# Transformer block: modulated latent attention with rotary keys, then a gated FFN

A Trainium2 kernel in raw Bass, and a series of changes to it. Each change is traced through the code, then its result is given.

The kernel normalises and modulates the input, projects it to latent queries and keys, and then runs eight head groups, one window w per group, each of 36 units over the twelve (query block, key tile) steps in STEPS. In a window PE makes scores, ACT takes exponentials into M.SUM or two M.PR slots, PE multiplies by the values, and the remaining slots are summed into M.SUM, the wide ones by DVE and the narrow ones by Pool. Side work such as row maxima and queries of later groups follows TABLES, with PSUM banks 3 to 7 shared by turn number in TURN. All order between engines comes from counting semaphores: S_.side counts filled banks, S_.free their releases, S_.ad the sums, S_.p the exponentials and S_.pv the value products.

## The inputs

The reference program's inputs, by name, type and shape:

~~~text
L0_attn_x: float32 [1, 1024, 512]
L0_attn_wq_a: float32 [128, 512]
L0_attn_q_a_ln_w: float32 [128]
L0_attn_wq_b: float32 [4096, 128]
L0_attn_wkv_a: float32 [96, 512]
L0_attn_kv_a_ln_w: float32 [32]
L0_attn_wkv_b: float32 [6144, 32]
L0_attn_wo: float32 [512, 4096]
L0_ffn_gate_w: int32 [1376, 512]
L0_ffn_gate_s: float32 [1]
L0_ffn_up_w: int32 [1376, 512]
L0_ffn_up_s: float32 [1]
L0_ffn_down_w: int32 [512, 1376]
L0_ffn_down_s: float32 [1]
L0_c: float32 [1, 512]
L0_wmod: float32 [512, 3072]
~~~

## The kernel

This version passes the check below. Parts that the changes do not touch are left out, as marked.

~~~python
import concourse.bass as bass
from concourse import mybir
from concourse.alu_op_type import AluOpType as ALU
from contextlib import ExitStack
import math
import numpy as np
F32 = mybir.dt.float32
F32R = mybir.dt.float32r
BF16 = mybir.dt.bfloat16
I32 = mybir.dt.int32
ACT = mybir.ActivationFunctionType
AX = mybir.AxisListType
P = 128
S, D, H = 1024, 512, 32
R, L, HALF = 128, 32, 32
NOPE, VD = 64, 128
I = 1376
G, HG = 8, 4
KR = 2 * HALF + L
MASK_ROWS = P - KR - 1
KD = D // P
NS = S // P
QB = 512
NQB = S // QB
NC, IT = I // P, I % P
NCH = NC + 1
EPS_RMS, EPS_LN = 1e-6, 1e-5
FLOOR = 0.25
MASKED = -1e30
STEPS = [(qb, kt) for qb in range(NQB) for kt in range((qb + 1) * QB // P)]
NSTEP = len(STEPS)
ADDS = [s for s in range(NSTEP) if STEPS[s][1] > 0]
NADD = len(ADDS)
ROWS = R + KR + 2 * HALF
KV = R + 2 * HALF
COLUMN_PARTS, ROW_PARTS = [1, 0, 4, 3], [2, 5]
PARTS = [(qt, kt) for qt in range(NS) for kt in range(qt + 1)]
HANDED = (1,)
def is_diagonal(k):
    return PARTS[k][0] == PARTS[k][1]
def mask_levels():
    sizes = [4] * (MASK_ROWS - 3) + [5] * 3
    starts = [sum(sizes[:n]) for n in range(len(sizes))]
    assert sum(sizes) == P - 1
    return list(zip(starts, sizes))
# ... lines 46 to 59 left out
            k[1, row, start + 1 + i:] = 2.0 ** at
    k[1, 0] = 1.0
    return np.concatenate([k, q]).transpose(1, 0, 2)
def softmax_scale():
    m = 0.1 * math.log(128.0) + 1.0
    return (NOPE + 2 * HALF) ** -0.5 * m * m
def width(s):
    qb, kt = STEPS[s]
    return min(QB, (qb + 1) * QB - kt * P)
def add_is_narrow(s):
    return width(s) <= 2 * P
def units_of(s):
    return width(s) // P
def first_tile(s):
    return (STEPS[s][0] + 1) * QB // P - units_of(s)
EXPS = [(s, i, min(2, units_of(s) - i)) for s in range(NSTEP) for i in range(0, units_of(s), 2)]
NEXP = len(EXPS)
FIRST_EXP = [min(e for e in range(NEXP) if EXPS[e][0] == s) for s in range(NSTEP)]
LAST_EXP = [max(e for e in range(NEXP) if EXPS[e][0] == s) for s in range(NSTEP)]
DIAGONALS = [s for s in range(NSTEP) if first_tile(s) == STEPS[s][1]]
UNITS = [(s, i) for s in range(NSTEP) for i in range(units_of(s))]
NUNIT = len(UNITS)
VALUE_LAG, ADD_LAG = 3, 2
HELD = [s for s in range(NSTEP - 1) if units_of(s) == 2]
def due(n, lag, held=()):
    after = [s + 1 if s in held else s for s in range(NSTEP)]
    return [((n - lag) // NUNIT * -1, s) for s in range(NSTEP)
            if UNITS.index((after[s], units_of(after[s]) - 1)) == (n - lag) % NUNIT]
VALUES = [due(n, VALUE_LAG, HELD) for n in range(NUNIT)]
SUMS = [due(n, ADD_LAG) for n in range(NUNIT)]
LATE_VALUES = [s for n in range(NUNIT) for ago, s in VALUES[n] if ago]
LATE_SUMS = [s for n in range(NUNIT) for ago, s in SUMS[n] if ago]
WIDE_ADDS = [s for s in ADDS if not add_is_narrow(s)]
NARROW_ADDS = [s for s in ADDS if add_is_narrow(s)]
def blocks_of(qb):
    return (qb + 1) * QB // P
class Signals:
    def __init__(self, sem):
        self.c, self.crow, self.small, self.rope, self.tables, self.wa = (
            sem("c_loaded"), sem("c_rows_loaded"), sem("small_loaded"), sem("rope_loaded"), sem("tables_loaded"), sem("wa_loaded"))
        self.x = [sem(f"x_tile{st}") for st in range(NS)]
        self.wm = [sem(f"wmod{n}_loaded") for n in range(6)]
        self.w, self.xr, self.wv = sem("weights_loaded"), sem("x_reloaded"), sem("wv_loaded")
# ... lines 103 to 109 left out
        self.tr, self.hi, self.lo = sem("h_turned"), sem("h_high"), sem("h_low")
        self.pj, self.ss, self.rt, self.inv = sem("projected"), sem("squares"), sem("rms_roots"), sem("rms_inverse")
        self.rk, self.vr = sem("key_products"), sem("values_kept")
        self.cr, self.kr, self.t2 = sem("latents_read"), sem("key_made"), sem("latents_turned")
# ... lines 114 to 142 left out
class Memory:
# ... lines 144 to 269 left out
    def take(self, name, shape, dt=F32):
# ... lines 271 to 274 left out
        self.at += (size + 31) // 32 * 32
        assert self.at <= 229344, name
        return self.nc.alloc_sbuf_tensor_at(name, shape, dt, offset=offset)
    def hidden_part(self, hl, b):
        whole = self.Q[:, b, hl].rearrange("p f h q -> p (f h q)")
        lo = whole.shape[1] // 2 if b == 0 else 0
        return whole[:, lo:lo + NCH * P].rearrange("p (c n) -> p c n", n=P)
    def key_parts(self, b):
        return self.key[:, b].rearrange("p (n c) -> p c n", c=3)
    def slot(self, s):
        qb, kt = STEPS[s]
        return self.SUM[qb] if kt == 0 else self.PR[:, ADDS.index(s) % 2]
    def out_of(self, g, qb):
        return self.attn[:, g, qb * QB:(qb + 1) * QB]
STAGE = [
    "p w p", "", "p p",
    "p p", "p", "p p even0 odd0",
    "p p", "p", "lat0 low0 split0 p",
    "den1 p inv1", "", "p p p",
    "p p", "p p", "p",
    "p even1 odd1", "p p", "p p",
    "", "p p", "",
    "p", "p p", "p lat1 low1",
    "", "", "split1 p p p join",
    "", "", "",
    "rows", "", "",
    "norm1", "", "den0 norm0 inv0",
]
def stage_table(w):
    table, part = [], 0
    for names in STAGE:
        entries = []
        for name in names.split():
            kind, half = (name[:-1], int(name[-1])) if name[-1].isdigit() else (name, None)
            if kind == "p":
                entries.append(("part", w + 1, part))
                part += 1
            elif kind in ("join", "rows"):
                entries.append((kind, w + 1))
            elif kind in ("den", "inv", "norm"):
                if w >= half:
                    entries.append((kind, w - half, half))
            elif w < G - 2:
                entries.append((kind, w + 2) if half is None else (kind, w + 2, half))
        table.append(entries)
    assert part == len(PARTS)
    return table
WINDOW_US = 57.0
SLACK = 0.04
def maxima_places(begin, end):
    places = [(begin + (end - begin) * k / len(PARTS), ("part", k), 0.7) for k in range(len(PARTS))]
    return places + [(end + 0.02, ("join",), 1.2), (end + 0.12, ("rows",), 0.3)]
def group_places(g, places):
    return [(place, (name[0], g) + name[1:], 0.0 if name[0] in ("even", "odd") and g in HANDED else busy)
            for place, name, busy in places]
def last_table():
    w = G - 1
    places = group_places(w, [(0.06 + 0.1 * m, ("fold", m), 1.3) for m in range(G)])
    places += group_places(w, [(0.3 + 0.3 * n, ("gate", n), 2.5) for n in range(2)])
    places += group_places(w, [(0.84 + 0.06 * st, ("high", st), 0.0) for st in range(2)])
    places += group_places(w, [(0.40 + 0.10 * d, ("mod", 2, d), 0.6) for d in range(KD)])
    places += [(0.15, ("den", w - 1, 1), 0.7), (0.16, ("inv", w - 1, 1), 0.8), (0.24, ("norm", w - 1, 1), 0.0)]
    places += [(0.42, ("den", w, 0), 0.7), (0.43, ("inv", w, 0), 0.8), (0.50, ("norm", w, 0), 0.0)]
    places.sort(key=lambda x: x[0])
    table = []
    free = 0.0
    for n in range(NUNIT):
        place = (n + 1) / NUNIT
        for ago, s in SUMS[n]:
            if s in WIDE_ADDS:
                free = max(free, place) + (HG * width(s) / 960 + 0.07) / WINDOW_US
        names = []
        while places and (n == NUNIT - 1 or max(places[0][0], free - SLACK) <= place):
            _, name, busy = places.pop(0)
            names.append(name)
            free = max(free, place) + busy / WINDOW_US
        table.append(names)
    for n in range(NUNIT):
        for name in [x for x in table[n] if x[0] == "den"]:
            inverse = ("inv",) + name[1:]
            for names in table:
                if inverse in names:
                    names.remove(inverse)
            table[n].remove(name)
            m = min(m for m in range(n, NUNIT) if VALUES[m])
            table[m] = [name] + table[m] + [inverse]
    return table
TABLES = [stage_table(w) for w in range(G - 1)] + [last_table()]
FIRST_FOLDS = [("w", 0)]
FIRST_QUERIES = [[(kind, 0, hf) for kind in ("even", "odd", "lat", "low", "split")] for hf in range(2)]
FIRST_QUERIES[1].remove(("low", 0, 1))
FIRST_QUERIES[1].insert(3, ("w", 1))
MOD_STEPS = [("modstep", 0, n, k) for n in range(2) for k in range(KD)]
INPUT_STEPS = {2: FIRST_FOLDS, NS - 3: FIRST_QUERIES[0][0:2], NS - 2: FIRST_QUERIES[0][2:5],
               NS - 1: [("rest", 0, 0)] + MOD_STEPS[0:1], NS: MOD_STEPS[1:2]}
FIRST_MAXIMA = MOD_STEPS[2:3]
MOD_PIECES = dict(zip((6, 12, 17, 21, 25), ([step] for step in MOD_STEPS[3:])))
MOD_PIECES.update({8: [("modrow", 0, 0)], 30: [("modrow", 0, 1)]})
LOW_PIECES = {0: [("low", 0, 1)], 14: [("low", 1, 0)], len(PARTS) - 1: [("lat", 1, 1)]}
HANDED_PIECES = {3: [("even", 1, 0)], 7: [("odd", 1, 0)], 11: [("lat", 1, 0), ("sum", 1, 0)], 14: [("split", 1, 0)],
                 22: [("even", 1, 1)], 26: [("odd", 1, 1)], 29: [("sum", 1, 1)]}
for key in [key for _, key, _ in sorted(group_places(0, maxima_places(0.0, 0.9)), key=lambda x: x[0])]:
    FIRST_MAXIMA.append(key)
    if key[0] == "part":
        FIRST_MAXIMA += HANDED_PIECES.get(key[2], []) + MOD_PIECES.get(key[2], []) + LOW_PIECES.get(key[2], [])
FIRST_MAXIMA.insert(FIRST_MAXIMA.index(("join", 0)) + 1, ("low", 1, 1))
FIRST_MAXIMA.append(("split", 1, 1))
BANKED = ("w", "even", "odd", "lat", "part", "rows", "den", "fold")
RINGS = ((5, 6, 7), (3, 4, 5, 6, 7))
FIRST_BANK = 3
def side_turns():
    order = sum(INPUT_STEPS.values(), []) + FIRST_QUERIES[1] + FIRST_MAXIMA
    for w in range(G):
        for names in TABLES[w]:
            order += names
    order.append(("den", G - 1, 1))
    return {key: n for n, key in enumerate(key for key in order if key[0] in BANKED)}
TURN = side_turns()
DEN0 = {w: TURN[("den", w, 0)] for w in range(G)}
DEN1 = {w: TURN[("den", w, 1)] for w in range(G)}
def side_banks():
    last, banks = {}, []
# ... lines 397 to 402 left out
BANKS = side_banks()
def bank_of(turn):
    return BANKS[turn]
def uses(bank, turn):
    return BANKS[:turn].count(bank)
def latent_bank(st):
    return 4 if st < NS - 1 else 2
def out_bank(st):
    return bank_of(len(TURN) + st % 2)
def freed(key):
    return uses(bank_of(TURN[key]), TURN[key]) + 1
def sp_program(nc, t, out, M, S_):
    sp = nc.sync
    def wait_free(engine, key):
        engine.wait_ge(S_.free[bank_of(TURN[key]) - FIRST_BANK], freed(key))
    def load_columns(n):
        sp.dma_start(M.mod_c[n], t["wmod_c"][n]).then_inc(S_.wm[n], 16)
    def load_rows(n):
        sp.wait_ge(S_.mc, n + 1)
        sp.dma_start(M.mod_r[n], t["wmod_r"][n]).then_inc(S_.wm[4 + n], 16)
    def load_weights(g):
        if g > 0:
            sp.wait_ge(S_.wl, g)
        sp.dma_start(M.WP[:], t["wq_pe"][g]).then_inc(S_.w, 16)
        sp.dma_start(M.WN[:].rearrange("p h r -> p (h r)"), t["wq_nope"][g]).then_inc(S_.w, 16)
        sp.dma_start(M.WK[:].rearrange("p h r -> p (h r)"), t["wk"][g]).then_inc(S_.w, 16)
    def send_queries(g, hf):
        cols = slice(hf * QB, hf * QB + QB)
        sp.wait_ge(S_.tl, 2 * g + hf + 1)
        if g > 1:
            sp.wait_ge(S_.sc, NEXP * (g - 2) + (FIRST_EXP[4] if hf == 0 else NEXP))
        for h in range(HG):
            sp.dma_start(M.Q[0:KR, g % 2, :, hf, h, :].bitcast(F32),
                         M.TQ[h * L:(h + 1) * L, :, :, cols].bitcast(F32)).then_inc(S_.q[hf][h], 16)
    def send_first(hf, hl):
# ... lines 438 to 441 left out
        else:
            sp.wait_ge(S_.tl, hf + 1)
            wait_free(sp, ("lat", 0, hf))
        for h in range(HG):
            sp.dma_start(M.Q[0:KR, 0, hl, hf, h, :].bitcast(F32),
                         M.TQ[h * L:(h + 1) * L, :, hl, cols].bitcast(F32)).then_inc(
                             S_.q[hf][h] if hl == 0 else S_.qr[hf], 16)
    def send_maxima(g):
        wait_free(sp, ("rows", g))
        if g == 0:
            sp.wait_ge(S_.mk, 64)
# ... lines 453 to 456 left out
    def send_mask_rows(kind, dst, done):
        n = dst.shape[1] // P
        sp.dma_start(dst.rearrange("p (n q) -> p n q", q=P).bitcast(F32),
                     M.mask_made[KR:P, kind, :].bitcast(F32).unsqueeze(1).broadcast_to([P - KR, n, P])).then_inc(done, 16)
    def copy_mask_rows(hl):
        sp.dma_start(M.Q[KR:P, 1, hl].rearrange("p f h q -> p (f h q)").bitcast(F32),
                     M.Q[KR:P, 0, hl].rearrange("p f h q -> p (f h q)").bitcast(F32)).then_inc(S_.mq[hl], 16)
    def load_wo(m):
        if m >= 2:
            sp.wait_ge(S_.side, TURN[("fold", G - 1, m - 2)] + 1)
        sp.dma_start(M.WO[m % 2], t["wo"][m].rearrange("p (h d) -> p h d", h=HG)).then_inc(S_.wo[m % 2], 16)
    def load_gates(ch):
        b, m = ch % 2, P if ch < NC else IT
        for k, name in ((0, "gate_w"), (1, "up_w")):
            sp.dma_start(M.WI[:, b, k, :, 0:m], t[name][:, :, ch * P:ch * P + m]).then_inc(S_.fw[b], 16)
    def load_down(ch):
        b, m = ch % 2, P if ch < NC else IT
        sp.dma_start(M.DI[0:m, b, :], t["down_w"][ch * P:ch * P + m, :]).then_inc(S_.fd[b], 16)
# ... lines 475 to 543 left out
    for half in range(2):
        cols = slice(half * D // 2, (half + 1) * D // 2)
        sp.wait_ge(S_.oh, half + 1)
        sp.dma_start(out[(NS - 1) * P:NS * P, cols], M.OT[:, 1, cols]).then_inc(S_.st[1], 16)
    sp.wait_ge(S_.nd, 16 * G)
    sp.wait_ge(S_.st[0], 16 * NS // 2)
    sp.wait_ge(S_.st[1], 16 * (NS // 2 + 1))
def pe_program(nc, M, PS, S_):
# ... lines 552 to 560 left out
    def shift_projected():
        pe.wait_ge(S_.wa, 16)
        pe.wait_ge(S_.tw, 1)
        for k in range(KD):
            ins = pe.matmul(PS[:, 5, 0:ROWS], M.twice[:, k, :], M.WA[:, k, :], start=(k == 0), stop=(k == KD - 1))
        ins.then_inc(S_.m, 1)
# ... lines 567 to 596 left out
    def turn_latents(st):
# ... lines 598 to 603 left out
        pe.transpose(half[:, 0:P], M.qn[:, b, :], M.ident[:])
        pe.transpose(half[0:KR, P:2 * P], M.key[:, b, :], M.ident[:]).then_inc(S_.t2, 1)
    def side_bank(turn):
        bank = bank_of(turn)
        if uses(bank, turn) > 0:
            pe.wait_ge(S_.free[bank - FIRST_BANK], uses(bank, turn))
        return PS[:, bank, :]
    def fold_nope(g):
        bank = side_bank(TURN[("w", g)])
        pe.wait_ge(S_.w, 48 * (g + 1))
        for n in range(HG // 2):
            ins = pe.matmul(bank[:, 2 * n * L:2 * (n + 1) * L], M.WN[:, n, :], M.WK[:, n, :], start=True, stop=True)
        ins.then_inc(S_.side, 1)
    def project_queries(kind, g, hf):
        block = ("even", "odd", "lat").index(kind)
        cols = slice(hf * 512, hf * 512 + 512)
        bank = side_bank(TURN[(kind, g, hf)])
# ... lines 621 to 626 left out
    def maxima_part(g, k):
        qt, kt = PARTS[k]
        f, rows = qt // 4, P if is_diagonal(k) else KR
        bank = side_bank(TURN[("part", g, k)])
        if kt == 0 and qt % 4 == 0:
            for h in range(HG):
                pe.wait_ge(S_.q[f][h], 16 * (g + 1))
        if k == 0 and g == 0:
            pe.wait_ge(S_.mk, 64)
        if k == 0 and g == 1:
            pe.wait_ge(S_.mq[0], 16)
        pe.matmul(bank, M.KH[0:rows, kt * P:(kt + 1) * P], M.Q[0:rows, g % 2, 0, f, :, qt % 4 * P:(qt % 4 + 1) * P],
                  start=True, stop=True).then_inc(S_.side, 1)
    def maxima_rows(g):
        bank = side_bank(TURN[("rows", g)])
        pe.wait_ge(S_.nm, 2 * g + 2)
        pe.transpose(bank[:, 0:P], M.NMj[:].rearrange("p f h n s -> p (f h n s)"), M.ident[:]).then_inc(S_.side, 1)
    def denominator(w, qb):
        bank = side_bank((DEN0, DEN1)[qb][w])
        pe.wait_ge(S_.ad, NADD * w + (3 if qb == 0 else NADD))
        for h in range(HG):
            ins = pe.matmul(bank[h * L:(h + 1) * L, :], M.ones[:], M.SUM[qb][:, h, :], start=True, stop=True)
        ins.then_inc(S_.side, 1)
    def fold_values(m):
        bank = side_bank(TURN[("fold", G - 1, m)])
        pe.wait_ge(S_.wv, 16)
        pe.wait_ge(S_.wo[m % 2], 16 * (m // 2 + 1))
# ... lines 654 to 656 left out
    def side(key):
        kind, g = key[0:2]
        if kind == "w":
            fold_nope(g)
        elif kind in ("even", "odd", "lat"):
            project_queries(kind, g, key[2])
        elif kind == "part":
            maxima_part(g, key[2])
        elif kind == "rows":
            maxima_rows(g)
        elif kind == "den":
            denominator(g, key[2])
        elif kind == "modstep":
            mod_rows(key[2], key[3])
        elif kind == "fold":
            fold_values(key[2])
    def keep_busy(bank, times):
        for _ in range(times):
            pe.matmul(PS[:, bank, :], M.identb[:], M.identb[:].unsqueeze(1).broadcast_to([P, HG, P]), start=True, stop=True)
# ... lines 676 to 701 left out
    def values(w, s):
        qb, kt = STEPS[s]
        wd = width(s)
        pe.wait_ge(S_.p, NEXP * w + LAST_EXP[s] + 1)
        if kt == 0 and 2 * w + qb > 0:
            pe.wait_ge(S_.o, 2 * w + qb)
# ... lines 708 to 741 left out
    for bank in RINGS[1][:2]:
        pe.wait_ge(S_.free[bank - FIRST_BANK], uses(bank, len(TURN)))
    for hf in range(2):
        pe.wait_ge(S_.qr[hf], 16 * HG)
# ... lines 746 to 775 left out
    for bank in RINGS[0]:
        pe.wait_ge(S_.free[bank - FIRST_BANK], uses(bank, len(TURN) - 1))
    for n, s in enumerate(LATE_VALUES):
        product_term(0, n)
# ... lines 780 to 783 left out
    denominator(G - 1, 1)
    pe.wait_ge(S_.p, NEXP * G)
    for st in range(1, NS):
        for n in range(1 if st == 1 else 0, 3):
# ... lines 788 to 822 left out
    for bank in RINGS[0]:
        pe.wait_ge(S_.free[bank - FIRST_BANK], uses(bank, len(TURN)))
    gate_or_up(1, 0, 0)
    gate_or_up(1, 0, 1)
# ... lines 827 to 840 left out
def act_program(nc, t, M, PS, S_):
# ... lines 842 to 847 left out
    def root(st):
        act.wait_ge(S_.mv, 2 * st + 2)
        act.activation(M.rstd[:, st:st + 1], M.mv[:, st, 1:2], ACT.Sqrt, bias=M.eps[:, 1:2]).then_inc(S_.sq, 1)
    def weights_modulated():
        act.wait_ge(S_.wa, 16)
        act.wait_ge(S_.mc, 1)
        for k in range(KD):
            ins = act.activation(M.WAH[:, k, :], M.WA[:, k, :], ACT.Copy, scale=M.mod_col[:, 0, k:k + 1])
        ins.then_inc(S_.wah, 1)
    def normalise_input(st):
        act.wait_ge(S_.rs, 2 * st + 2)
        act.activation(M.x[:, st, :], M.x[:, st, :], ACT.Identity, scale=M.rstd[:, st:st + 1],
                       bias=M.shift[:, st:st + 1]).then_inc(S_.xn, 1)
    def h_high(st):
        act.wait_ge(S_.tr, st + 1)
        act.activation(M.hH[:, st].rearrange("p k n -> p (k n)"), PS[:, st % 2, :], ACT.Copy).then_inc(S_.hi, 1)
# ... lines 864 to 875 left out
    def latents_high(st):
# ... lines 877 to 880 left out
        act.activation(M.QNH[:, cols], half[:, 0:P], ACT.Copy)
        act.activation(M.KH[0:KR, cols], half[0:KR, P:2 * P], ACT.Copy).then_inc(S_.qh, 1)
    def weights_high(g):
        turn = TURN[("w", g)]
# ... lines 885 to 896 left out
    def queries_copied(kind, g, hf):
        turn = TURN[(kind, g, hf)]
        act.wait_ge(S_.side, turn + 1)
        act.wait_ge(S_.tl, 2 * g + hf - (1 if (g, hf) == (1, 0) else 0))
        act.activation(M.RT[:, ("even", "odd").index(kind), :], PS[:, bank_of(turn), :], ACT.Copy).then_inc(
            S_.free[bank_of(turn) - FIRST_BANK], 1)
    def latent_high(g, hf):
# ... lines 904 to 912 left out
    def gate_copied(key):
        act.wait_ge(S_.gp, key[2] + 1)
        act.activation((M.gate_a, M.gate_b)[key[2]][:], PS[:, key[2], :], ACT.Copy).then_inc(S_.gcp, 1)
# ... lines 916 to 924 left out
    def side(key):
        if key[0] == "w":
            weights_high(key[1])
        elif key[0] in ("even", "odd") and key[1] in HANDED:
            queries_copied(key[0], key[1], key[2])
        elif key[0] == "lat":
            latent_high(key[1], key[2])
        elif key[0] == "modrow":
            gate_copied(key)
        elif key[0] == "split":
            split_high(key[1], key[2])
        elif key[0] == "high":
            attn_high(key[2])
    def attn_high(st):
        act.wait_ge(S_.no, 2 * (G - 1) + st * P // QB + 1)
        if st == 0:
            act.wait_ge(S_.side, TURN[("fold", G - 1, G - 1)] + 1)
        if st >= 2:
            act.wait_ge(S_.y, st - 1)
        act.activation(M.AH[:, st % 2], M.attn[:, :, st * P:(st + 1) * P], ACT.Copy).then_inc(S_.ah, 1)
    def exponentials(w, e):
# ... lines 946 to 952 left out
        elif i == 0:
            j = ADDS.index(s)
            before = NSTEP * w + ADDS[j - 2] - (NSTEP if j < 2 else 0)
            if before > 0:
                act.wait_ge(S_.pv, before + 1)
                act.wait_ge(S_.ad, NADD * w + j - 1)
        banks = PS[:, 2 * (turn % 2):2 * (turn % 2) + n, :].rearrange("p u (h q) -> p u h q", q=P)
        tiles = M.slot(s)[:, :, i * P:(i + n) * P].rearrange("p h (u q) -> p u h q", q=P)
        act.activation(tiles, banks, ACT.Exp).then_inc(S_.p, 1)
    def empty(w, qb):
        act.wait_ge(S_.pv, NSTEP * w + (4 if qb == 0 else NSTEP))
        act.activation(M.out_of(w, qb), PS[:, 4, :], ACT.Copy).then_inc(S_.o, 1)
# ... lines 965 to 1000 left out
    def root2(st):
        b = st % 2
        act.wait_ge(S_.mv2, 2 * st + 2)
        act.activation(M.rstd[:, b:b + 1], M.mv[:, b, 1:2], ACT.Sqrt, bias=M.eps[:, 1:2]).then_inc(S_.sq2, 1)
# ... lines 1005 to 1013 left out
    def chunk_high(ch):
        b, m = ch % 2, P if ch < NC else IT
        act.wait_ge(S_.fw[b], 32 * (ch // 2 + 1))
        if ch >= 2:
            act.wait_ge(S_.fu, ch - 1)
        act.activation(M.FH[b][:, :, :, 0:m], M.WI[:, b, :, :, 0:m], ACT.Copy).then_inc(S_.fh, 1)
    act.wait_ge(S_.pv, NSTEP * G)
    act.wait_ge(S_.ad, NADD * G)
    act.activation(M.rstd[:, 2:3], M.eps[:, 1:2], ACT.Sqrt)
    for st in range(NS - 1):
# ... lines 1024 to 1030 left out
    def down_high(ch):
        m = P if ch < NC else IT
        act.wait_ge(S_.fd[ch % 2], 16 * (ch // 2 + 1))
        act.activation(M.DH[0:m, ch, :], M.DI[0:m, ch % 2, :], ACT.Copy).then_inc(S_.fdh, 1)
# ... lines 1035 to 1073 left out
def dve_program(nc, M, PS, S_):
    dve = nc.vector
    def moments(st):
        dve.wait_ge(S_.x[st], 16)
        dve.bn_stats(M.stats[:, st, :], M.x[:, st, :]).then_inc(S_.mv, 1)
        dve.wait_ge(S_.mv, 2 * st + 1)
        dve.bn_aggr(M.mv[:, st, :], M.stats[:, st, :]).then_inc(S_.mv, 1)
    def inverse_root(st):
        dve.wait_ge(S_.sq, st + 1)
        dve.reciprocal(M.rstd[:, st:st + 1], M.rstd[:, st:st + 1]).then_inc(S_.rs, 1)
        dve.wait_ge(S_.rs, 2 * st + 1)
        dve.tensor_scalar(M.shift[:, st:st + 1], M.mv[:, st, 0:1], M.rstd[:, st:st + 1], -1.0, ALU.mult,
                          ALU.mult).then_inc(S_.rs, 1)
    def mod_column(n, d):
        return dve.tensor_tensor_reduce(out=M.mod_c[n][:, d, :], in0=M.mod_c[n][:, d, :], in1=M.c_rows[:], scale=1.0,
                                        scalar=1.0 if n % 2 == 0 else 0.0, op0=ALU.mult, op1=ALU.add,
                                        accum_out=M.mod_col[:, n, d:d + 1])
    def mod_first(n):
        dve.wait_ge(S_.silur, 1)
        dve.wait_ge(S_.wm[n], 16)
        for d in range(KD):
            ins = mod_column(n, d)
        ins.then_inc(S_.mc, 1)
    def shift_twice():
        dve.wait_ge(S_.mc, 2)
        dve.wait_ge(S_.one, 2)
        dve.tensor_copy(M.twice[:, :, 0:L + 1:L], M.mod_col[:, 1, :].unsqueeze(2).broadcast_to([P, KD, 2])).then_inc(S_.tw, 1)
    def mod_late(n, d):
        dve.wait_ge(S_.wm[n], 16)
        mod_column(n, d).then_inc(S_.mc, 1)
    def weights_rest():
        dve.wait_ge(S_.wah, 1)
        for k in range(KD):
            ins = dve.scalar_tensor_tensor(out=M.WAL[:, k, :], in0=M.WA[:, k, :], scalar=M.mod_col[:, 0, k:k + 1],
                                           in1=M.WAH[:, k, :].bitcast(F32), op0=ALU.mult, op1=ALU.subtract)
        ins.then_inc(S_.wal, 1)
    def shift_split():
# ... lines 1111 to 1113 left out
        low = M.bias[L:L + 1, :]
        dve.tensor_tensor(low, PS[L:L + 1, 5, 0:ROWS], low.bitcast(F32), ALU.subtract).then_inc(S_.bias, 1)
    def h_low(st):
        dve.wait_ge(S_.hi, st + 1)
        dve.tensor_tensor(M.hL[st].rearrange("p k n -> p (k n)"), PS[:, st % 2, :],
                          M.hH[:, st].rearrange("p k n -> p (k n)").bitcast(F32), ALU.subtract).then_inc(S_.lo, 1)
    def scale(st):
        b = st % 2
        bank = PS[:, 2 + b, :]
        dve.wait_ge(S_.rt, st + 1)
        dve.reciprocal(M.rms[:, b, :], M.rms[:, b, :]).then_inc(S_.inv, 1)
        if st >= 2:
            dve.wait_ge(S_.t2, st - 1)
# ... lines 1127 to 1129 left out
        dve.tensor_tensor(M.rot[:, b, 1, :], bank[:, KV + L:ROWS], M.rope_k[:, st, 1, :], ALU.mult).then_inc(S_.rk, 1)
        dve.wait_ge(S_.inv, st + 1)
        dve.tensor_scalar(M.qn[:, b, :], bank[:, 0:R], M.rms[:, b, 0:1], None, ALU.mult)
        dve.scalar_tensor_tensor(out=M.key_parts(b)[:, 2], in0=bank[:, KV:KV + L], scalar=M.rms[:, b, 1:2],
                                 in1=M.lnkv[:], op0=ALU.mult, op1=ALU.mult).then_inc(S_.cr, 1)
    def latents_low(st):
# ... lines 1136 to 1140 left out
        dve.tensor_tensor(M.KL[0:KR, cols], half[0:KR, P:2 * P], M.KH[0:KR, cols].bitcast(F32),
                          ALU.subtract).then_inc(S_.ql, 1)
    def even(g, hf):
        turn = TURN[("even", g, hf)]
        cols = slice(hf * 512, hf * 512 + 512)
        half = 2 * g + hf
        dve.wait_ge(S_.side, turn + 1)
        if half > 1:
            dve.wait_ge(S_.tl, half)
        rt = M.RT2 if half == 1 else M.RT
        dve.tensor_tensor(rt[:, 0, :], PS[:, bank_of(turn), :], M.cos[:, cols], ALU.mult)
        dve.tensor_tensor(rt[:, 3, :], PS[:, bank_of(turn), :], M.sin[:, cols], ALU.mult).then_inc(S_.free[bank_of(turn) - FIRST_BANK], 1)
    def odd(g, hf):
        turn = TURN[("odd", g, hf)]
        cols = slice(hf * 512, hf * 512 + 512)
        dve.wait_ge(S_.side, turn + 1)
# ... lines 1157 to 1159 left out
        if (g, hf) == (0, 0):
            for kind in ("even", "odd"):
                dve.wait_ge(S_.free[bank_of(TURN[(kind, g, hf)]) - FIRST_BANK], freed((kind, g, hf)))
            dve.tensor_tensor(rt[:, 0, :], rt[:, 0, :], rt[:, 1, :], ALU.subtract).then_inc(S_.re, 1)
            dve.tensor_tensor(rt[:, 3, :], rt[:, 2, :], rt[:, 3, :], ALU.add).then_inc(S_.re, 1)
    def latent(g, hf):
        turn = TURN[("lat", g, hf)]
        cols = slice(hf * 512, hf * 512 + 512)
        dve.wait_ge(S_.lh, 2 * g + hf + 1)
        dve.tensor_tensor(M.TQ[:, 2, 1, cols], PS[:, bank_of(turn), :], M.TQ[:, 2, 0, cols].bitcast(F32),
                          ALU.subtract).then_inc(S_.free[bank_of(turn) - FIRST_BANK], 1)
    def part_reduced(g, k):
        qt, kt = PARTS[k]
        turn = TURN[("part", g, k)]
        if k == 0 and g == 0:
            dve.wait_ge(S_.mask, 2)
        dve.wait_ge(S_.side, turn + 1)
        dve.tensor_reduce(M.MX[:, kt, qt // 4, :, qt % 4, :],
                          PS[:, bank_of(turn), :].rearrange("p (h s q) -> p h s q", h=HG, q=L), axis=AX.X, op=ALU.max,
                          apply_transpose=True).then_inc(S_.free[bank_of(turn) - FIRST_BANK], 1)
    def join(g):
        last = ("part", g, len(PARTS) - 1)
        dve.wait_ge(S_.free[bank_of(TURN[last]) - FIRST_BANK], freed(last))
        if g > 0:
            dve.wait_ge(S_.side, TURN[("rows", g - 1)] + 1)
        for f in range(2):
            dve.tensor_reduce(M.NMj[:, f].rearrange("p h n s -> p (h n s)"),
                              M.MX[:, 0:NS // 2 * (f + 1), f].rearrange("p k h n s -> p (h n s) k"), axis=AX.X,
                              op=ALU.max).then_inc(S_.nm, 1)
    def rows_reduced(g):
        turn = TURN[("rows", g)]
        dve.wait_ge(S_.side, turn + 1)
        if g > 0:
# ... lines 1193 to 1201 left out
    def invert(w, qb):
        half = 2 * w + qb
        dve.wait_ge(S_.free[bank_of((DEN0, DEN1)[qb][w]) - FIRST_BANK], freed(("den", w, qb)))
        dve.reciprocal(M.inverse[:], M.RD[:].rearrange("p (n l) -> p n l", l=L)[:, :, 0]).then_inc(S_.rd, 1)
        dve.wait_ge(S_.rd, 2 * half + 1)
        dve.transpose(M.RD[:].rearrange("p (n l) -> p n l", l=L),
                      M.inverse[:].unsqueeze(2).broadcast_to([P, QB // L, L])).then_inc(S_.rd, 1)
    def fold_copied(m):
        turn = TURN[("fold", G - 1, m)]
        dve.wait_ge(S_.side, turn + 1)
        if m == 0:
            dve.wait_ge(S_.sc, NEXP * (G - 1))
        dve.tensor_copy(M.MH[:, m, :], PS[:, bank_of(turn), :]).then_inc(S_.mh, 1)
        dve.wait_ge(S_.mh, m + 1)
        dve.tensor_tensor(M.ML[:, m, :], PS[:, bank_of(turn), :], M.MH[:, m, :].bitcast(F32),
                          ALU.subtract).then_inc(S_.free[bank_of(turn) - FIRST_BANK], 1)
    def floor_gate(n):
        gate = (M.gate_a, M.gate_b)[n]
        size, twice = M.floor[:, 0, :], M.floor[:, 1, :]
        dve.scalar_tensor_tensor(out=size, in0=gate[:], scalar=-1.0, in1=gate[:], op0=ALU.mult, op1=ALU.max).then_inc(S_.gt, 1)
        dve.tensor_scalar(twice, gate[:], 0.0, 2.0, ALU.is_ge, ALU.mult).then_inc(S_.gt, 1)
        dve.wait_ge(S_.gt, 4 * n + 2)
        dve.tensor_scalar(size, size, FLOOR, None, ALU.max).then_inc(S_.gt, 1)
        dve.wait_ge(S_.gt, 4 * n + 3)
        dve.scalar_tensor_tensor(out=gate[:], in0=twice, scalar=-1.0, in1=size, op0=ALU.add, op1=ALU.mult).then_inc(S_.gt, 1)
        dve.wait_ge(S_.gt, 4 * n + 4)
    def side(key):
        kind, g = key[0:2]
        if kind == "even" and g not in HANDED:
            even(g, key[2])
        elif kind == "odd" and g not in HANDED:
            odd(g, key[2])
        elif kind == "low":
            latent(g, key[2])
        elif kind == "part":
            part_reduced(g, key[2])
        elif kind == "rows":
            rows_reduced(g)
        elif kind == "join":
            join(g)
        elif kind == "mod":
            mod_late(key[2], key[3])
        elif kind == "den":
            sums_copied(g, key[2])
        elif kind == "inv":
            invert(g, key[2])
        elif kind == "fold":
            fold_copied(key[2])
        elif kind == "gate":
            floor_gate(key[2])
    def add(w, s):
        qb, kt = STEPS[s]
        wd = width(s)
        j = ADDS.index(s)
        dve.wait_ge(S_.p, NEXP * w + LAST_EXP[s] + 1)
        if kt == 1:
            dve.wait_ge(S_.pv, NSTEP * w + s)
        if NADD * w + j > 0:
            dve.wait_ge(S_.ad, NADD * w + j)
        sums = M.SUM[qb][:, :, QB - wd:QB]
        dve.tensor_tensor(sums, sums, M.slot(s)[:, :, 0:wd], ALU.add).then_inc(S_.ad, 1)
    dve.wait_ge(S_.const, 5)
    dve.wait_ge(S_.silu, 1)
    for k in range(KD):
        ins = dve.tensor_scalar(M.scb[:, k, :].rearrange("p (n l) -> p n l", l=L),
                                M.ones[:].unsqueeze(1).broadcast_to([P, P // L, L]), M.silu_c[:, k:k + 1], None, ALU.mult)
    ins.then_inc(S_.scb, 1)
    mod_first(0)
    moments(0)
    inverse_root(0)
# ... lines 1272 to 1281 left out
    for st in range(NS + 1):
# ... lines 1283 to 1297 left out
        if st == 1:
            dve.tensor_scalar(M.lnq[:], M.lnq[:], softmax_scale(), None, ALU.mult).then_inc(S_.lnq, 1)
        if st == NS - 3:
            dve.wait_ge(S_.tables, 32)
        for key in INPUT_STEPS.get(st, ()):
            side(key)
    for key in FIRST_QUERIES[1] + FIRST_MAXIMA:
        side(key)
    for w in range(G):
        for n in range(NUNIT):
            for ago, s in SUMS[n]:
                if ago <= w and s in WIDE_ADDS:
                    add(w - ago, s)
            for name in TABLES[w][n]:
                side(name)
    for s in LATE_SUMS:
        if s in WIDE_ADDS:
            add(G - 1, s)
    def attn_low(st):
        dve.wait_ge(S_.ah, st + 1)
        dve.tensor_tensor(M.AL[:, st % 2], M.attn[:, :, st * P:(st + 1) * P], M.AH[:, st % 2].bitcast(F32),
                          ALU.subtract).then_inc(S_.al, 1)
    def gated(st):
        b = st % 2
        dve.wait_ge(S_.y, st + 1)
        if st >= 2:
            dve.wait_ge(S_.yg, st - 1)
# ... lines 1325 to 1338 left out
    def h2_high(st):
        dve.wait_ge(S_.full2, st + 1)
        dve.tensor_copy(M.h2H[:, :, st * P:(st + 1) * P], M.full2[:, st % 2]).then_inc(S_.hi2, 1)
    def chunk_low(ch):
        b, m = ch % 2, P if ch < NC else IT
        dve.wait_ge(S_.fh, ch + 1)
        dve.tensor_tensor(M.FL[b][:, :, :, 0:m], M.WI[:, b, :, :, 0:m], M.FH[b][:, :, :, 0:m].bitcast(F32),
                          ALU.subtract).then_inc(S_.fl, 1)
# ... lines 1347 to 1368 left out
    def down_low(ch):
        m = P if ch < NC else IT
        dve.wait_ge(S_.fdh, ch + 1)
        dve.tensor_tensor(M.DL[0:m, ch, :], M.DI[0:m, ch % 2, :], M.DH[0:m, ch, :].bitcast(F32),
                          ALU.subtract).then_inc(S_.fdl, 1)
# ... lines 1374 to 1414 left out
    for half in range(2):
        cols = slice(half * D // 2, (half + 1) * D // 2)
        dve.wait_ge(S_.yr2, NS + half)
        dve.tensor_tensor(M.OT[:, 1, cols], M.x1[:, NS - 1, cols], M.Y2[:, 1, cols], ALU.add).then_inc(S_.oh, 1)
def pool_program(nc, M, S_):
    pool = nc.gpsimd
# ... lines 1421 to 1441 left out
    def keys(st):
# ... lines 1443 to 1445 left out
        if st >= 2:
            pool.wait_ge(S_.t2, st - 1)
        pool.tensor_tensor(M.key_parts(b)[:, 0:2], rot[:, 0], rot[:, 1], ALU.add).then_inc(S_.kr, 1)
        pool.wait_ge(S_.cr, st + 1)
        pool.tensor_copy(M.V[:, st, :], M.key_parts(b)[:, 2]).then_inc(S_.vr, 1)
    def weights_low(g):
        pool.wait_ge(S_.wh, g + 1)
        pool.tensor_tensor(M.WL[:], M.WF[:], M.WH[:].bitcast(F32), ALU.subtract).then_inc(S_.wl, 1)
    def rotate(g, hf):
        for kind in ("even", "odd"):
            pool.wait_ge(S_.free[bank_of(TURN[(kind, g, hf)]) - FIRST_BANK], freed((kind, g, hf)))
        rt = M.RT2 if (g, hf) == (0, 1) else M.RT
        pool.tensor_tensor(rt[:, 0, :], rt[:, 0, :], rt[:, 1, :], ALU.subtract).then_inc(S_.re, 1)
        pool.tensor_tensor(rt[:, 3, :], rt[:, 2, :], rt[:, 3, :], ALU.add).then_inc(S_.re, 1)
    def rotate_even(g, hf):
        cols = slice(hf * 512, hf * 512 + 512)
        half = 2 * (g - 1) + hf
        pool.wait_ge(S_.free[bank_of(TURN[("even", g, hf)]) - FIRST_BANK], freed(("even", g, hf)))
        pool.tensor_tensor(M.RT[:, 3, :], M.RT[:, 0, :], M.sin[:, cols], ALU.mult).then_inc(S_.rp, 1)
        pool.wait_ge(S_.rp, 4 * half + 1)
        pool.tensor_tensor(M.RT[:, 0, :], M.RT[:, 0, :], M.cos[:, cols], ALU.mult).then_inc(S_.rp, 1)
    def rotate_odd(g, hf):
        cols = slice(hf * 512, hf * 512 + 512)
        half = 2 * (g - 1) + hf
        pool.wait_ge(S_.free[bank_of(TURN[("odd", g, hf)]) - FIRST_BANK], freed(("odd", g, hf)))
        pool.tensor_tensor(M.RT[:, 2, :], M.RT[:, 1, :], M.cos[:, cols], ALU.mult).then_inc(S_.rp, 1)
        pool.wait_ge(S_.rp, 4 * half + 3)
        pool.tensor_tensor(M.RT[:, 1, :], M.RT[:, 1, :], M.sin[:, cols], ALU.mult).then_inc(S_.rp, 1)
    def rotated_sum(g, hf):
        pool.wait_ge(S_.rp, 4 * (2 * (g - 1) + hf) + 4)
        pool.tensor_tensor(M.RT[:, 0, :], M.RT[:, 0, :], M.RT[:, 1, :], ALU.subtract).then_inc(S_.re, 1)
        pool.tensor_tensor(M.RT[:, 3, :], M.RT[:, 2, :], M.RT[:, 3, :], ALU.add).then_inc(S_.re, 1)
    def narrow_add(w, s):
        qb, kt = STEPS[s]
        wd = width(s)
        j = ADDS.index(s)
        pool.wait_ge(S_.p, NEXP * w + LAST_EXP[s] + 1)
        pool.wait_ge(S_.ad, NADD * w + j)
        sums = M.SUM[qb][:, :, QB - wd:QB]
        pool.tensor_tensor(sums, sums, M.slot(s)[:, :, 0:wd], ALU.add).then_inc(S_.ad, 1)
    def split_low(g, hf):
        cols = slice(hf * 512, hf * 512 + 512)
        if (g, hf) != (0, 1):
            pool.wait_ge(S_.free[bank_of(TURN[("lat", g, hf)]) - FIRST_BANK], freed(("lat", g, hf)))
        pool.wait_ge(S_.th, 2 * g + hf + 1)
        pool.tensor_tensor(M.TQ[:, 0:2, 1, cols], M.RE2 if (g, hf) == (0, 1) else M.RE, M.TQ[:, 0:2, 0, cols].bitcast(F32),
                           ALU.subtract).then_inc(S_.tl, 1)
    def normalise(w, qb):
        pool.wait_ge(S_.o, 2 * w + qb + 1)
        pool.wait_ge(S_.rd, 2 * (2 * w + qb + 1))
        pool.tensor_tensor(M.out_of(w, qb), M.out_of(w, qb), M.RD[:], ALU.mult).then_inc(S_.no, 1)
    def side(key):
        kind, g = key[0:2]
        if kind == "w":
            weights_low(g)
        elif kind == "even" and g in HANDED:
            rotate_even(g, key[2])
        elif kind == "odd" and g in HANDED:
            rotate_odd(g, key[2])
        elif kind == "sum":
            rotated_sum(g, key[2])
        elif kind == "odd" and (g, key[2]) != (0, 0):
            rotate(g, key[2])
        elif kind == "rest" or kind == "split" and (g, key[2]) != (0, 0):
            split_low(g, key[2])
        elif kind == "norm":
            normalise(g, key[2])
    for st in range(NS + 1):
        if st < NS:
            keys(st)
        if st == NS - 3:
            pool.wait_ge(S_.tables, 32)
        for key in INPUT_STEPS.get(st, ()):
            side(key)
    for key in FIRST_QUERIES[1] + FIRST_MAXIMA:
        side(key)
    for w in range(G):
        for n in range(NUNIT):
            for ago, s in SUMS[n]:
                if ago <= w and s in NARROW_ADDS:
                    narrow_add(w - ago, s)
            for name in TABLES[w][n]:
                side(name)
    for s in LATE_SUMS:
        if s in NARROW_ADDS:
            narrow_add(G - 1, s)
    normalise(G - 1, 1)
    def residual(st):
        pool.wait_ge(S_.yr, st + 1)
        pool.tensor_tensor(M.x1[:, st, :], M.x1[:, st, :], M.Y[:, st % 2], ALU.add).then_inc(S_.yg, 1)
    def h2_low(st):
        pool.wait_ge(S_.hi2, st + 1)
        cols = slice(st * P, (st + 1) * P)
        pool.tensor_tensor(M.h2L[:, :, cols], M.full2[:, st % 2], M.h2H[:, :, cols].bitcast(F32),
                           ALU.subtract).then_inc(S_.lo2, 1)
# ... lines 1541 to 1547 left out
    for st in range(NS - 1):
        b = st % 2
        pool.wait_ge(S_.yr2, st + 1)
        if st >= 2:
            pool.wait_ge(S_.st[b], 16 * (st // 2))
        pool.tensor_tensor(M.OT[:, b], M.x1[:, st, :], M.Y2[:, b], ALU.add).then_inc(S_.ot, 1)
def build(nc, t, out):
    with ExitStack() as top:
        S_ = Signals(lambda name: top.enter_context(nc.semaphore(name)))
        PS = top.enter_context(nc.psum_tensor("PS", [P, 8, 512], F32))
        M = Memory(nc)
# ... lines 1559 to 1566 left out
    def corr(r):
        return dim * math.log(orig / (r * 2 * math.pi)) / (2 * math.log(base))
# ... lines 1569 to 1576 left out
def kernel(**inputs):
# ... lines 1578 to 1591 left out
    t = {
        "x": a["L0_attn_x"][0],
        "c": a["L0_c"].reshape(KD, P).T,
        "c_rows": np.tile(a["L0_c"], (P, 1)),
# ... lines 1596 to 1599 left out
        "lnkv": np.tile(a["L0_attn_kv_a_ln_w"], (P, 1)),
        "ffn_s": np.tile(np.concatenate([a["L0_ffn_gate_s"], a["L0_ffn_up_s"], a["L0_ffn_down_s"]]), (P, 1)),
        "cos": np.tile(cosT, (4, 1)),
        "sin": np.tile(sinT, (4, 1)),
# ... lines 1604 to 1617 left out
    for name, v in t.items():
        v = np.ascontiguousarray(v)
        arrays["in_" + name] = v
        aps[name] = nc.dram_tensor("in_" + name, v.shape, mybir.dt.from_np(v.dtype), kind="ExternalInput").ap()
    out = nc.dram_tensor("out_0", (S, D), F32, kind="ExternalOutput").ap()
# ... lines 1623 to 1626 left out
~~~

## The check

Each version is built for the chip and then run in the instruction-level simulator with its race detector on. The run must end, and the outputs must be finite and agree with the reference within bounds. A version can fail by a data race (a PSUM bank conflict among them), a semaphore race, a deadlock, NaN or inf, wrong values, a read of memory that it has not written, or a refusal by the build. The simulator fills memory that was never written with NaN and refuses most reads of bytes that still belong to an earlier tile.

## Change 1, to the kernel above

~~~diff
--- before.py
+++ after.py
@@ -349,6 +349,12 @@
             names.append(name)
             free = max(free, place) + busy / WINDOW_US
         table.append(names)
+    if w < G - 2:
+        for name, n in ((("odd", w + 2, 0), 10), (("lat", w + 2, 1), 21), (("low", w + 2, 1), 22)):
+            for names in table:
+                if name in names:
+                    names.remove(name)
+            table[n].append(name)
     for n in range(NUNIT):
         for name in [x for x in table[n] if x[0] == "den"]:
             inverse = ("inv",) + name[1:]
@@ -1306,7 +1312,7 @@
     for w in range(G):
         for n in range(NUNIT):
             for ago, s in SUMS[n]:
-                if ago <= w and s in WIDE_ADDS:
+                if ago <= w and s in ADDS:
                     add(w - ago, s)
             for name in TABLES[w][n]:
                 side(name)
~~~

The change adds a block to last_table that moves three query entries when w < G - 2, and makes the DVE window loop call add for every step in ADDS instead of WIDE_ADDS. Two things are to be checked: whether each step is added into M.SUM exactly once with one S_.ad increment, and whether the query entries in TABLES keep an order that satisfies every S_.free and S_.tl wait.

`SUMS[10]` holds step 2, of width 256. `s in ADDS` is true for it, so DVE at w = 0 calls `add(0, 2)`. Pool's loop is untouched: `s in NARROW_ADDS` also holds, and it calls `narrow_add(0, 2)`. `ADDS.index(2)` is 1, so both wait for `S_.p` at 5 and `S_.ad` at 1, and both read and rewrite `M.SUM[0][:, :, 256:512]`.

`add(0, 1)` raises `S_.ad` to 1, and that one increment meets the `S_.ad` wait of both engines. No line makes either wait for the other's sum, so DVE reads columns that Pool is writing. Steps 2, 3, 10 and 11 would also count twice, 14 per window before the last against `NADD` = 10, but step 2 of the first window is the first doubled step, so the collision is met before the miscount matters.

The query block stands in `last_table`, where `w = G - 1` is 7 and `w < G - 2` asks for 7 < 6. It never runs, and `TABLES` keeps its order. The doubled sum remains a data race.

Verdict: it fails with a data race.

Result: the version failed with a data race.

~~~text
RaceCondition: Single-core race (core 0)
READ(wide_65) without proper synchronization with prior op WRITE(wide_65) which is Pool instruction #57, but this READ is only synchronized with Pool instructions through #53.
Prior Instruction I-1637 :  PL TensorTensor wait:S[added]>=1 out=[dt.float32@wide_65_set+8448:[[10240, 128], [512, 4], [1, 256]]] in=[dt.float32@wide_65_set+8448:[[10240, 128], [512, 4], [1, 256]], dt.float32@PR_73_set+2048:[[6144, 128], [512, 4], [1, 256]]] op=AluOpType.add  update:S[added]++1
Current Instruction I-2274 : DVE TensorTensor wait:S[added]>=1 out=[dt.float32@wide_65_set+8448:[[10240, 128], [512, 4], [1, 256]]] in=[dt.float32@wide_65_set+8448:[[10240, 128], [512, 4], [1, 256]], dt.float32@PR_73_set+2048:[[6144, 128], [512, 4], [1, 256]]] op=AluOpType.add  update:S[added]++1
~~~

## Change 2, to the kernel above

~~~diff
--- before.py
+++ after.py
@@ -89,8 +89,6 @@
 SUMS = [due(n, ADD_LAG) for n in range(NUNIT)]
 LATE_VALUES = [s for n in range(NUNIT) for ago, s in VALUES[n] if ago]
 LATE_SUMS = [s for n in range(NUNIT) for ago, s in SUMS[n] if ago]
-WIDE_ADDS = [s for s in ADDS if not add_is_narrow(s)]
-NARROW_ADDS = [s for s in ADDS if add_is_narrow(s)]
 def blocks_of(qb):
     return (qb + 1) * QB // P
 class Signals:
@@ -286,39 +284,9 @@
         return self.SUM[qb] if kt == 0 else self.PR[:, ADDS.index(s) % 2]
     def out_of(self, g, qb):
         return self.attn[:, g, qb * QB:(qb + 1) * QB]
-STAGE = [
-    "p w p", "", "p p",
-    "p p", "p", "p p even0 odd0",
-    "p p", "p", "lat0 low0 split0 p",
-    "den1 p inv1", "", "p p p",
-    "p p", "p p", "p",
-    "p even1 odd1", "p p", "p p",
-    "", "p p", "",
-    "p", "p p", "p lat1 low1",
-    "", "", "split1 p p p join",
-    "", "", "",
-    "rows", "", "",
-    "norm1", "", "den0 norm0 inv0",
-]
-def stage_table(w):
-    table, part = [], 0
-    for names in STAGE:
-        entries = []
-        for name in names.split():
-            kind, half = (name[:-1], int(name[-1])) if name[-1].isdigit() else (name, None)
-            if kind == "p":
-                entries.append(("part", w + 1, part))
-                part += 1
-            elif kind in ("join", "rows"):
-                entries.append((kind, w + 1))
-            elif kind in ("den", "inv", "norm"):
-                if w >= half:
-                    entries.append((kind, w - half, half))
-            elif w < G - 2:
-                entries.append((kind, w + 2) if half is None else (kind, w + 2, half))
-        table.append(entries)
-    assert part == len(PARTS)
-    return table
+QUERY_PLACES = [(0.10, ("w",), 0.8), (0.26, ("even", 0), 1.2),
+                (0.29, ("odd", 0), 1.2), (0.34, ("lat", 0), 0.3), (0.36, ("low", 0), 0.9), (0.38, ("split", 0), 0.0),
+                (0.47, ("even", 1), 1.2), (0.50, ("odd", 1), 1.2), (0.55, ("lat", 1), 0.3), (0.57, ("low", 1), 0.9), (0.60, ("split", 1), 0.0)]
 WINDOW_US = 57.0
 SLACK = 0.04
 def maxima_places(begin, end):
@@ -327,13 +295,19 @@
 def group_places(g, places):
     return [(place, (name[0], g) + name[1:], 0.0 if name[0] in ("even", "odd") and g in HANDED else busy)
             for place, name, busy in places]
-def last_table():
-    w = G - 1
-    places = group_places(w, [(0.06 + 0.1 * m, ("fold", m), 1.3) for m in range(G)])
-    places += group_places(w, [(0.3 + 0.3 * n, ("gate", n), 2.5) for n in range(2)])
-    places += group_places(w, [(0.84 + 0.06 * st, ("high", st), 0.0) for st in range(2)])
-    places += group_places(w, [(0.40 + 0.10 * d, ("mod", 2, d), 0.6) for d in range(KD)])
-    places += [(0.15, ("den", w - 1, 1), 0.7), (0.16, ("inv", w - 1, 1), 0.8), (0.24, ("norm", w - 1, 1), 0.0)]
+def window_table(w):
+    places = []
+    if w == G - 1:
+        places += group_places(w, [(0.06 + 0.1 * m, ("fold", m), 1.3) for m in range(G)])
+        places += group_places(w, [(0.3 + 0.3 * n, ("gate", n), 2.5) for n in range(2)])
+        places += group_places(w, [(0.84 + 0.06 * st, ("high", st), 0.0) for st in range(2)])
+        places += group_places(w, [(0.40 + 0.10 * d, ("mod", 2, d), 0.6) for d in range(KD)])
+    else:
+        places += group_places(w + 1, maxima_places(0.03, 0.76))
+        if w < G - 2:
+            places += group_places(w + 2, QUERY_PLACES)
+    if w > 0:
+        places += [(0.15, ("den", w - 1, 1), 0.7), (0.16, ("inv", w - 1, 1), 0.8), (0.24, ("norm", w - 1, 1), 0.0)]
     places += [(0.42, ("den", w, 0), 0.7), (0.43, ("inv", w, 0), 0.8), (0.50, ("norm", w, 0), 0.0)]
     places.sort(key=lambda x: x[0])
     table = []
@@ -341,7 +315,7 @@
     for n in range(NUNIT):
         place = (n + 1) / NUNIT
         for ago, s in SUMS[n]:
-            if s in WIDE_ADDS:
+            if s in ADDS:
                 free = max(free, place) + (HG * width(s) / 960 + 0.07) / WINDOW_US
         names = []
         while places and (n == NUNIT - 1 or max(places[0][0], free - SLACK) <= place):
@@ -349,6 +323,12 @@
             names.append(name)
             free = max(free, place) + busy / WINDOW_US
         table.append(names)
+    if w < G - 2:
+        for name, n in ((("odd", w + 2, 0), 10), (("lat", w + 2, 1), 21), (("low", w + 2, 1), 22)):
+            for names in table:
+                if name in names:
+                    names.remove(name)
+            table[n].append(name)
     for n in range(NUNIT):
         for name in [x for x in table[n] if x[0] == "den"]:
             inverse = ("inv",) + name[1:]
@@ -359,7 +339,7 @@
             m = min(m for m in range(n, NUNIT) if VALUES[m])
             table[m] = [name] + table[m] + [inverse]
     return table
-TABLES = [stage_table(w) for w in range(G - 1)] + [last_table()]
+TABLES = [window_table(w) for w in range(G)]
 FIRST_FOLDS = [("w", 0)]
 FIRST_QUERIES = [[(kind, 0, hf) for kind in ("even", "odd", "lat", "low", "split")] for hf in range(2)]
 FIRST_QUERIES[1].remove(("low", 0, 1))
@@ -1306,13 +1286,12 @@
     for w in range(G):
         for n in range(NUNIT):
             for ago, s in SUMS[n]:
-                if ago <= w and s in WIDE_ADDS:
+                if ago <= w and s in ADDS:
                     add(w - ago, s)
             for name in TABLES[w][n]:
                 side(name)
     for s in LATE_SUMS:
-        if s in WIDE_ADDS:
-            add(G - 1, s)
+        add(G - 1, s)
     def attn_low(st):
         dve.wait_ge(S_.ah, st + 1)
         dve.tensor_tensor(M.AL[:, st % 2], M.attn[:, :, st * P:(st + 1) * P], M.AH[:, st % 2].bitcast(F32),
@@ -1475,14 +1454,6 @@
         pool.wait_ge(S_.rp, 4 * (2 * (g - 1) + hf) + 4)
         pool.tensor_tensor(M.RT[:, 0, :], M.RT[:, 0, :], M.RT[:, 1, :], ALU.subtract).then_inc(S_.re, 1)
         pool.tensor_tensor(M.RT[:, 3, :], M.RT[:, 2, :], M.RT[:, 3, :], ALU.add).then_inc(S_.re, 1)
-    def narrow_add(w, s):
-        qb, kt = STEPS[s]
-        wd = width(s)
-        j = ADDS.index(s)
-        pool.wait_ge(S_.p, NEXP * w + LAST_EXP[s] + 1)
-        pool.wait_ge(S_.ad, NADD * w + j)
-        sums = M.SUM[qb][:, :, QB - wd:QB]
-        pool.tensor_tensor(sums, sums, M.slot(s)[:, :, 0:wd], ALU.add).then_inc(S_.ad, 1)
     def split_low(g, hf):
         cols = slice(hf * 512, hf * 512 + 512)
         if (g, hf) != (0, 1):
@@ -1521,14 +1492,8 @@
         side(key)
     for w in range(G):
         for n in range(NUNIT):
-            for ago, s in SUMS[n]:
-                if ago <= w and s in NARROW_ADDS:
-                    narrow_add(w - ago, s)
             for name in TABLES[w][n]:
                 side(name)
-    for s in LATE_SUMS:
-        if s in NARROW_ADDS:
-            narrow_add(G - 1, s)
     normalise(G - 1, 1)
     def residual(st):
         pool.wait_ge(S_.yr, st + 1)
~~~

The change builds every window's table with window_table in place of stage_table and last_table, and moves the narrow sums from Pool's narrow_add to DVE's add. Two things are to be checked: whether window_table orders even, odd, lat, low and split so that every S_.side, S_.free and S_.tl wait can be met, and whether add counts S_.ad as denominator and exponentials expect.

`window_table` pops its places in sorted order. Worked out for w < G - 2, with the three moves, half 0 has even at n = 9, odd 10, lat 13, low 14, split 15; half 1 has even at 18, odd and then lat at 21, low 22, split 26. `side_turns` numbers `TURN` from these tables. A lat bank is released under another key, low: one part stands between them in half 0, two in half 1, and the windows' ring `(5, 6, 7)` returns to a bank after three turns. The `S_.tl` wait of half 1's even looks back to split at 15; that of half 0's looks back to the split before this window. Each wait can be met.

Only DVE sums now. Steps 1, 2, 3 come at n = 8, 10, 11, steps 5 to 9 at 19 to 34, steps 10 and 11 at n = 0 and 1 of the next window, one increment each, in the order of j. `denominator` asks 10w + 3 at n = 16 and the full ten at n = 6 of the next window; `exponentials` asks 10w + j - 1, the slot's previous sum. `LATE_SUMS` completes 80.

Verdict: it passes the check.

Result: the version passed the check.

## Change 3, to the kernel above

~~~diff
--- before.py
+++ after.py
@@ -1259,7 +1259,7 @@
         if NADD * w + j > 0:
             dve.wait_ge(S_.ad, NADD * w + j)
         sums = M.SUM[qb][:, :, QB - wd:QB]
-        dve.tensor_tensor(sums, sums, M.slot(s)[:, :, 0:wd], ALU.add).then_inc(S_.ad, 1)
+        dve.tensor_tensor(sums, sums, M.slot(w, s), ALU.add).then_inc(S_.ad, 1)
     dve.wait_ge(S_.const, 5)
     dve.wait_ge(S_.silu, 1)
     for k in range(KD):
@@ -1305,11 +1305,11 @@
         side(key)
     for w in range(G):
         for n in range(NUNIT):
-            for ago, s in SUMS[n]:
-                if ago <= w and s in WIDE_ADDS:
-                    add(w - ago, s)
             for name in TABLES[w][n]:
-                side(name)
+                if name[0] == "add" and name[2] in WIDE_ADDS:
+                    add(name[1], name[2])
+                else:
+                    side(name)
     for s in LATE_SUMS:
         if s in WIDE_ADDS:
             add(G - 1, s)
~~~

The change makes add read M.slot(w, s) whole instead of a slice of M.slot(s), and takes the wide sums inside the windows from "add" entries of TABLES instead of SUMS. Two things are to be checked: whether the call M.slot(w, s) fits the definition of slot and yields wd columns, and whether TABLES holds an "add" entry for every wide sum that S_.ad must count.

`def slot(self, s)` takes one step, and the new call passes two arguments, which Python would reject when `add` runs. Yet `add` has only two callers. One needs a name with `name[0] == "add"`. The other filters `LATE_SUMS`, which holds steps 10 and 11, through `WIDE_ADDS`, which is steps 1 and 5 to 9. The second caller never fires, so the faulty call is met only if `TABLES` supplies entries.

`stage_table` appends part, join, rows, den, inv, norm and the query kinds; `last_table` appends fold, gate, high, mod, den, inv and norm. Neither makes an "add" entry. So `add` is never called, the bad call stays unreached, and no wide sum raises `S_.ad`.

At w = 0, Pool's `narrow_add(0, 2)` waits for `S_.ad` at 1, which `add(0, 1)` should have given; the count stays 0 and Pool stops. ACT's exponential of step 3, with j = 2, also waits for 1. Then `scores(0, 4, 2)` on PE waits for `S_.p` at 6, PE fills no further bank, and DVE's part reductions wait on `S_.side`. The kernel deadlocks.

Verdict: it deadlocks.

Result: the version deadlocked.

~~~text
DeadlockException: Deadlock detected!
simulate(): machine quiescent with 53 timeline(s) still parked — deadlock:
  core 0 I-1637: parked on SemWait { wait: SyncWait { sync_type: semaphore, id: 192, ant_name: Some("added"), wait_mode: sem_ge_imm, wait_value: Some(1), wait_reg: None }, receive_overhead_ns: 35 }
  core 0 I-1639: parked on DeviceAcquire { device: Engine { engine: Pool, component: WAIT_STAGE }, role: OTHER, parts: DeviceParts { mask: 65535, mode: 0 } }
  core 0 I-212: parked on SemWait { wait: SyncWait { sync_type: semaphore, id: 162, ant_name: Some("bank6_free"), wait_mode: sem_ge_imm, wait_value: Some(26), wait_reg: None }, receive_overhead_ns: 0 }
[cut]
~~~

## Change 4, to the kernel above

~~~diff
--- before.py
+++ after.py
@@ -1311,8 +1311,7 @@
             for name in TABLES[w][n]:
                 side(name)
     for s in LATE_SUMS:
-        if s in WIDE_ADDS:
-            add(G - 1, s)
+        add(G - 1, s)
     def attn_low(st):
         dve.wait_ge(S_.ah, st + 1)
         dve.tensor_tensor(M.AL[:, st % 2], M.attn[:, :, st * P:(st + 1) * P], M.AH[:, st % 2].bitcast(F32),
~~~

The change removes the WIDE_ADDS test from the DVE loop over LATE_SUMS, so DVE calls add(G - 1, s) for every step in that list. Two things are to be checked: whether each step in LATE_SUMS is added into M.SUM by exactly one engine, and whether S_.ad reaches NADD * G only when the last sum is complete.

With `ADD_LAG` = 2, the units that spill over a window's end are 34 and 35, so `LATE_SUMS` is steps 10 and 11, of widths 256 and 128. Both are in `NARROW_ADDS`, and Pool's closing loop still calls `narrow_add(G - 1, s)` for them. DVE now calls `add(G - 1, s)` for them too. Each late step has two writers.

For step 10, `ADDS.index(10)` is 8, so both engines wait for `S_.ad` at 10 * 7 + 8 = 78 and `S_.p` at 159. Both then read and rewrite `M.SUM[1][:, :, 256:512]`. `add(7, 9)` brings the count to 78 for both at once; no line orders them, so Pool reads columns that DVE's sum is writing.

The count breaks as well: two increments for step 10 take `S_.ad` to 80, which is `NADD * G`, while step 11 is not yet summed, so `denominator(G - 1, 1)` and ACT's closing wait could pass early. That comes only after step 10's two sums, so the collision on `M.SUM[1]` is met first, a data race.

Verdict: it fails with a data race.

Result: the version failed with a data race.

~~~text
RaceCondition: Single-core race (core 0)
READ(PR_73) without proper synchronization with prior op WRITE(PR_73) which is DVE instruction #636, but this READ is only synchronized with DVE instructions through #635.
Prior Instruction I-3213 : DVE TensorTensor wait:S[added]>=78 out=[dt.float32@PR_73_set+4352:[[6144, 128], [512, 4], [1, 256]]] in=[dt.float32@PR_73_set+4352:[[6144, 128], [512, 4], [1, 256]], dt.float32@PR_73_set:[[6144, 128], [512, 4], [1, 256]]] op=AluOpType.add  update:S[added]++1
Current Instruction I-1859 :  PL TensorTensor wait:S[added]>=78 out=[dt.float32@PR_73_set+4352:[[6144, 128], [512, 4], [1, 256]]] in=[dt.float32@PR_73_set+4352:[[6144, 128], [512, 4], [1, 256]], dt.float32@PR_73_set:[[6144, 128], [512, 4], [1, 256]]] op=AluOpType.add  update:S[added]++1
~~~

## Change 5, on top of change 2

~~~diff
--- before.py
+++ after.py
@@ -66,8 +66,6 @@
 def width(s):
     qb, kt = STEPS[s]
     return min(QB, (qb + 1) * QB - kt * P)
-def add_is_narrow(s):
-    return width(s) <= 2 * P
 def units_of(s):
     return width(s) // P
 def first_tile(s):
@@ -350,7 +348,7 @@
 FIRST_MAXIMA = MOD_STEPS[2:3]
 MOD_PIECES = dict(zip((6, 12, 17, 21, 25), ([step] for step in MOD_STEPS[3:])))
 MOD_PIECES.update({8: [("modrow", 0, 0)], 30: [("modrow", 0, 1)]})
-LOW_PIECES = {0: [("low", 0, 1)], 14: [("low", 1, 0)], len(PARTS) - 1: [("lat", 1, 1)]}
+LOW_PIECES = {0: [("low", 0, 1)], 16: [("low", 1, 0)], len(PARTS) - 1: [("lat", 1, 1)]}
 HANDED_PIECES = {3: [("even", 1, 0)], 7: [("odd", 1, 0)], 11: [("lat", 1, 0), ("sum", 1, 0)], 14: [("split", 1, 0)],
                  22: [("even", 1, 1)], 26: [("odd", 1, 1)], 29: [("sum", 1, 1)]}
 for key in [key for _, key, _ in sorted(group_places(0, maxima_places(0.0, 0.9)), key=lambda x: x[0])]:
~~~

The change removes the function add_is_narrow and moves the entry ("low", 1, 0) in FIRST_MAXIMA from after part 14 to after part 16. Two things are to be checked: whether no remaining code uses add_is_narrow, and whether latent(1, 0) frees the bank of ("lat", 1, 0) through S_.free before any maxima_part that DVE must reduce ahead of it needs that bank.

In the version it starts from, `WIDE_ADDS` and `NARROW_ADDS` are gone and `window_table` tests `s in ADDS`. No printed line calls `add_is_narrow`, so its removal changes nothing.

Counting the `BANKED` keys in `side_turns`, `("lat", 1, 0)` behind part 11 has turn 22, and parts 12 to 16 have turns 23 to 27. This phase goes round `RINGS[1]`, banks 3 to 7; PE settles banks 3 and 4 through `RINGS[1][:2]` before the windows. Five banks bring turn 27 back to the bank of turn 22. So part 16's `side_bank` waits for an `S_.free` count that includes the release by `latent(1, 0)`.

The Trainium skill's PSUM page calls VectorE's queue strict FIFO, and there `latent(1, 0)` now stands behind `part_reduced(0, 16)`. That reduction waits for `S_.side` at 28, which only part 16's matmul can give. PE waits for `latent(1, 0)`, it waits behind the reduction, and the reduction waits for PE. Pool's `split_low(1, 0)` waits on the same release. Nothing can move: a deadlock.

Verdict: it deadlocks.

Result: the version deadlocked.

~~~text
DeadlockException: Deadlock detected!
simulate(): machine quiescent with 43 timeline(s) still parked — deadlock:
  core 0 I-1610: parked on SemWait { wait: SyncWait { sync_type: semaphore, id: 162, ant_name: Some("bank6_free"), wait_mode: sem_ge_imm, wait_value: Some(6), wait_reg: None }, receive_overhead_ns: 8 }
  core 0 I-187: parked on SemWait { wait: SyncWait { sync_type: semaphore, id: 168, ant_name: Some("rot_low"), wait_mode: sem_ge_imm, wait_value: Some(3), wait_reg: None }, receive_overhead_ns: 0 }
  core 0 I-2088: parked on SemWait { wait: SyncWait { sync_type: semaphore, id: 158, ant_name: Some("side_filled"), wait_mode: sem_ge_imm, wait_value: Some(28), wait_reg: None }, receive_overhead_ns: 7 }
[cut]
~~~

## Change 6, on top of change 2

~~~diff
--- before.py
+++ after.py
@@ -66,8 +66,6 @@
 def width(s):
     qb, kt = STEPS[s]
     return min(QB, (qb + 1) * QB - kt * P)
-def add_is_narrow(s):
-    return width(s) <= 2 * P
 def units_of(s):
     return width(s) // P
 def first_tile(s):
@@ -619,7 +617,7 @@
                   start=True, stop=True).then_inc(S_.side, 1)
     def maxima_rows(g):
         bank = side_bank(TURN[("rows", g)])
-        pe.wait_ge(S_.nm, 2 * g + 2)
+        pe.wait_ge(S_.nm, g + 1)
         pe.transpose(bank[:, 0:P], M.NMj[:].rearrange("p f h n s -> p (f h n s)"), M.ident[:]).then_inc(S_.side, 1)
     def denominator(w, qb):
         bank = side_bank((DEN0, DEN1)[qb][w])
~~~

The change removes the function add_is_narrow and lowers the S_.nm wait in maxima_rows from 2 * g + 2 to g + 1. Two things are to be checked: whether S_.nm at g + 1 proves that both tensor_reduce instructions of join(g) have written M.NMj before the transpose reads it, and whether no remaining code uses add_is_narrow.

`join(g)` loops `for f in range(2)` and ends each `tensor_reduce` with `.then_inc(S_.nm, 1)`. The first fills `M.NMj[:, 0]`, the second `M.NMj[:, 1]`, so after `join(g)` the count stands at 2g + 2. `maxima_rows(g)` reads `M.NMj[:]` whole, both halves, in one transpose.

At g = 0 the new wait asks for 1. The f = 0 reduction alone brings `S_.nm` to 1, and PE is released while the f = 1 reduction is still running on DVE. PE's other wait, in `side_bank`, is for a release of its PSUM bank and says nothing of `M.NMj`. So the transpose reads `M.NMj[:, 1]` with no line ordering it behind the write. At g = 1 the wait for 2 is already met by `join(0)`, so neither half of `join(1)` would be covered, but the rows of g = 0 come first.

`add_is_narrow` was called by `WIDE_ADDS` and `NARROW_ADDS`, both already absent in the version it starts from, so its removal alters nothing. The weakened wait is a data race on `M.NMj`.

Verdict: it fails with a data race.

Result: the version failed with a data race.

~~~text
RaceCondition: Single-core race (core 0)
READ(NMj_87) without proper synchronization with prior op WRITE(NMj_87) which is DVE instruction #175, but this READ is only synchronized with DVE instructions through #174.
Prior Instruction I-2131 : DVE TensorReduce out=[dt.float32@NMj_87_set+64:[[128, 128], [1, 64]]] in=[dt.float32@MX_77_set+64:[[1024, 128], [1, 64], [128, 8]]] op=AluOpType.max axis=AxisListType.X  update:S[maxima_joined]++1
Current Instruction I-3945 :  PE Matmult wait:S[maxima_joined]>=1 out=[dt.float32@PS_set+3584:[[4096, 128], [1, 128]]] in=[dt.float32@ident_49_set:[[128, 128], [1, 128]], dt.float32@NMj_87_set:[[128, 128], [1, 128]]] start_tensor_calc=True stop_tensor_calc=True is_transpose=True tile_size=(128, 128) tile_position=(0, 0)  update:S[side_filled]++1
~~~
